# A change to a kernel

A Trainium2 kernel in raw Bass. Each change is traced through the code before it is run; then its result is given, and at the end why.

## The inputs

The reference program's inputs, by name, type and shape:

~~~text
x: float32 [8, 1024, 128]
adj: int32 [8, 1024, 1024]
L0_gnn_W: float32 [256, 128]
L0_gnn_b: float32 [128]
L0_ffn_hl_w: float32 [4, 32, 128]
L0_ffn_hl_b: float32 [4, 32]
L0_ffn_wq: float32 [4, 4, 32, 32]
L0_ffn_wk: float32 [4, 32, 32]
L0_ffn_wv: float32 [4, 32, 32]
L0_ffn_gate_w: float32 [4, 4, 128]
L0_ffn_gate_b: float32 [4, 4]
L0_ffn_ln_g: float32 [32]
L0_ffn_ln_b: float32 [32]
L0_ffn_fc1_w: float32 [32, 32]
L0_ffn_fc1_b: float32 [32]
L0_ffn_fc2_w: float32 [32, 32]
L0_ffn_fc2_b: float32 [32]
L0_ffn_fnorm_g: float32 [32]
L0_ffn_fnorm_b: float32 [32]
L0_ffn_fgate_w: float32 [4, 128]
~~~

## The kernel

This version passes the check below. Parts that the changes do not touch are left out, as marked.

~~~python
import concourse.bass as bass
from concourse import mybir
from contextlib import ExitStack
def build(nc, x, adj, gnn_w, gnn_b, hl_t, hl_brow, hl_bcol, wq_t, wk_t, wv_t, gate_t, gate_b,
          ln_g, ln_b, fc1_t, fc1_b, fc2_t, fc2_b, fn_g, fn_b, fgate_t, out):
    F32, F32R, BF16 = mybir.dt.float32, mybir.dt.float32r, mybir.dt.bfloat16
    U32, I32 = mybir.dt.uint32, mybir.dt.int32
    ALU = mybir.AluOpType
    ACT = mybir.ActivationFunctionType
    AX = mybir.AxisListType
    B, N, C = x.shape
    P = 128
    T = N // P
    NH, NE, D = 4, 4, 32
    TOP = 25
    ROUNDS = -(-(TOP + 1) // 8)
    ZROW = B * N
    NEG = -1.0e30
    HALF = N // 2
    SCALE = float(D) ** 0.5
    EPS1, EPS2 = 1e-5, 1e-8
    LAG = 4
# ... lines 23 to 30 left out
    with ctx:
        sb = lambda name, shape, dt=F32: ctx.enter_context(nc.sbuf_tensor(name, shape, dt))
        sem = lambda name: ctx.enter_context(nc.semaphore(name))
# ... lines 34 to 42 left out
        eps = sb("eps", [P, 2])
# ... lines 44 to 47 left out
        w_hlrep = sb("w_hlrep", [P, NH, 4, D])
        b_hlrow = sb("b_hlrow", [1, NH * D])
        b_hlrep = sb("b_hlrep", [P, NH])
# ... lines 51 to 53 left out
        w_q = sb("w_q", [P, NH * NE, 3, D], F32R)
        w_k = sb("w_k", [P, NH, 3, D], F32R)
        w_v = sb("w_v", [P, NH, D], F32R)
        w_gate = sb("w_gate", [P, NH, NE])
        w_gatex = sb("w_gatex", [P, NH, NE, NE])
        pick = sb("pick", [P, NE])
# ... lines 60 to 63 left out
        cols = {k: sb(k + "_col", [P, 1]) for k in ("ln_g", "ln_b", "fc1_b", "fc2_b", "fn_g", "fn_b")}
        xa = sb("xa", [P, T, C])
        stats = sb("stats", [P, T, 6])
        mv = sb("mv", [P, T, 2])
        rstd = sb("rstd", [P, T])
        xn = sb("xn", [P, T, C])
# ... lines 70 to 79 left out
        xr = sb("xr", [P, T, C])
# ... lines 81 to 83 left out
        x2 = sb("x2", [P, T, C])
        stats2 = sb("stats2", [P, T, 6])
        mv2 = sb("mv2", [P, T, 2])
        rstd2 = sb("rstd2", [P, T])
        xn2 = sb("xn2", [P, T, C])
        xn2_t = sb("xn2_t", [P, N])
        resid = sb("resid", [P, T, NH * D])
        sx_rep = [sb(f"sx_rep{i}", [P, N]) for i in range(2)]
        sx_st = sb("sx_st", [P, N], F32R)
        q_st = [sb(f"q_st{i}", [P, NE, N], F32R) for i in range(2)]
        k_st = [sb(f"k_st{i}", [P, N], F32R) for i in range(2)]
        v_sb = [sb(f"v_sb{i}", [P, T, D]) for i in range(2)]
# ... lines 96 to 101 left out
        o_t = sb("o_t", [P, N])
        den_t = sb("den_t", [P, N])
        lg = sb("lg", [P, T, NE])
        part_lg = sb("part_lg", [P, T, NE, NE])
        rden = sb("rden", [P, T, NE])
        lg_s = sb("lg_s", [P, T, NE])
        lg_e = sb("lg_e", [P, T, NE])
# ... lines 109 to 114 left out
        ty_t, tyc, tsq, trs = (probs_all[:, N * i:N * (i + 1)] for i in range(4))
        ty = xn2[:, :, :].rearrange("p t c -> p (t c)")
        tfx, tr, tz, tfo = o_t[:, :], agg_t[:, :], wmix[:, :], xn_t[:, :]
        tl = sb("tl", [P, 4, T, NH])
        t8 = sb("t8", [P, 3, T])
        tout = tm
        bank = [ctx.enter_context(nc.psum_tensor(f"bank{i}", [P, 512], F32)) for i in range(8)]
        G, MX, ST, PVO, PVD = bank[0:2], bank[2:4], bank[4:6], bank[6], bank[7]
# ... lines 123 to 135 left out
        rows_in = sem("rows_in")
        x2_stored, mix_stored = sem("x2_stored"), sem("mix_stored")
# ... lines 138 to 145 left out
        pre_step = psem("pre_step")
        pre_act = psem("pre_act")
        rank_step = psem("rank_step")
        neigh_dve = psem("neigh_dve")
        post_pe, post_act, post_dve = psem("post_pe"), psem("post_act"), psem("post_dve")
        resid_pe, resid_dve = psem("resid_pe"), psem("resid_dve")
        job_pe = psem("job_pe")
        proj_act, proj_dve = psem("proj_act"), psem("proj_dve")
# ... lines 154 to 156 left out
        st_pe, exp_act, pv_pe = psem("st_pe"), psem("exp_act"), psem("pv_pe")
        out_dve, den_act = psem("out_dve"), psem("den_act")
        gate_dve, gate_act = psem("gate_dve"), psem("gate_act")
        tail_pe, tail_act, tail_dve = psem("tail_pe"), psem("tail_act"), psem("tail_dve")
        end_pe, end_act, end_sp = psem("end_pe"), psem("end_act"), psem("end_sp")
        BARRIER = [(end_pe, go_pe), (end_act, go_act), (end_sp, go_sp)]
        RANK = 2 * ROUNDS + 2
        INDEXED, FLOORED = RANK - 2, RANK - 1
        rank_at = lambda i, step: i * (RANK - 1) + min(step, RANK - 2)
        NORMED = 4
        POST_PE = ["agg0", "agg1", "xn0", "xn1", "h0", "h1", "xt0", "xt1"]
        POST_ACT = ["agg0", "agg1", "xn0", "xn1", "std", "xt0", "xt1"]
        POST_DVE = ["x20", "x21", "stat", "aggr", "rstd", "xn2"]
        at = lambda names, k: names.index(k) + 1
# ... lines 171 to 182 stand in the diff
                      "w0", "mix0", "w1", "mix1"]
        job_at = lambda n, k: JOBS.index((n, k)) + 1
        job_bank = lambda n, k: G[JOBS.index((n, k)) % 2]
        pact_at = lambda n, k: n * len(P_ACT) + P_ACT.index(k) + 1
        pdve_at = lambda n, k: n * len(P_DVE) + P_DVE.index(k) + 1
        gate_at = lambda n, k: n * len(GATE_STEPS) + GATE_STEPS.index(k) + 1
        def job_freed(n, k):
            if k in ("sx0", "sx1", "v"):
                return proj_act, pact_at(n, k)
            if k == "m":
                return mrow_act, n + 1
            if k in GATE:
                return gate_dve, gate_at(n, {"lg": "pl", "row0": "w0", "row1": "w1"}[k])
            return proj_dve, pdve_at(n, k)
        MAXT = [(i, kb, min(512, P * (i + 1) - 512 * kb)) for i in range(T) for kb in range(1 + i // 4)]
# ... lines 198 to 203 stand in the diff
                 for h in "01"]
        T_DVE = [k + h for k in ("y", "yc", "yn", "h1", "h2", "z", "zc", "zn",
# ... lines 206 to 224 stand in the diff
                if mine is BARRIER:
                    e.drain()
                    for end, _ in BARRIER:
# ... lines 228 to 252 left out
        def _(sp):
# ... lines 254 to 268 left out
            def load_adj(b, i):
                if i >= 2:
                    sp.wait_ge(rank_step, rank_at(i - 2, 1))
                sp.dma_start(adj_t[i % 2][:, :], adj_v[b, i]).then_inc(adj_in[i % 2], 16)
            def phase(p, kind=None):
                k = p if kind is None else kind
                pre, post, att, tail = k < B - 1, 0 <= k < B, 1 <= k <= B, k >= LAG
# ... lines 276 to 283 left out
                if tail:
# ... lines 285 to 288 left out
                    wait(sp, x2_stored, 16 * (b + 1))
                    sp.dma_start(tm[:, :, :], mix_d[b]).then_inc(tail_in, 16)
                    sp.dma_start(tx[:, :, :], x2_d[b]).then_inc(tail_in, 16)
                if tail:
                    wait(sp, tail_dve, at(T_DVE, "out1"))
                    sp.dma_start(out_v[b], tout[:, :, :]).then_inc(out_stored, 16)
                if pre:
                    if k == 0:
                        sp.wait_ge(s_zero, 16 * B)
# ... lines 298 to 311 stand in the diff
                    wait(sp, gate_dve, gate_at(NH - 1, "mix1"))
                    sp.dma_start(mix_d[p - 1], mixed[:, :, :, :].rearrange("p t n d -> p t (n d)"))\
                      .then_inc(mix_stored, 16)
                if post:
                    wait(sp, post_dve, at(POST_DVE, "x21"))
                    sp.dma_start(x2_d[p], x2[:, :, :]).then_inc(x2_stored, 16)
            phases(sp, phase, BARRIER[2])
            sp.wait_ge(out_stored, 16 * B)
        @block.gpsimd
        def _(pool):
# ... lines 322 to 337 left out
            for m in (ident, identb):
                pool.affine_select(out=m[:, :], in_=m[:, :], compare_op=ALU.not_equal, fill=1.0,
                                   base=0, pattern=[[-1, P]], channel_multiplier=1).then_inc(s_masks, 1)
            pool.affine_select(out=pick[:, :], in_=pick[:, :], compare_op=ALU.not_equal, fill=1.0,
                               base=0, pattern=[[-D, NE]], channel_multiplier=1).then_inc(s_masks, 1)
            pool.affine_select(out=mask_qk[:, :], in_=mask_qk[:, :], compare_op=ALU.is_ge, fill=NEG,
                               base=0, pattern=[[-1, P]], channel_multiplier=1).then_inc(s_masks, 1)
            pool.affine_select(out=mask_kq[:, :], in_=mask_kq[:, :], compare_op=ALU.is_ge, fill=NEG,
                               base=0, pattern=[[1, P]], channel_multiplier=-1).then_inc(s_masks, 1)
# ... lines 347 to 373 left out
        def _(act):
# ... lines 375 to 379 left out
            for r in range(4):
                q = slice(D * r, D * r + D)
                act.dma_start(b_hlrep[q, :], hl_bcol).then_inc(s_wload2, 16)
                for name, src in (("ln_g", ln_g), ("ln_b", ln_b), ("fc1_b", fc1_b),
                                  ("fc2_b", fc2_b), ("fn_g", fn_g), ("fn_b", fn_b)):
                    act.dma_start(cols[name][q, :], src).then_inc(s_wload2, 16)
            act.wait_ge(s_wload2, 16 * (5 + 4 * 7))
            act.wait_ge(s_const, 3)
            def post(stage):
                if stage == "std":
                    act.wait_ge(post_dve, at(POST_DVE, "aggr"))
                    act.activation(rstd2[:, :], mv2[:, :, 1], ACT.Sqrt, bias=eps[:, 0:1])\
                       .then_inc(post_act, 1)
                    return
                dst = {"agg": agg_t, "xn": xn_t, "xt": xn2_t}[stage]
                for h in range(2):
# ... lines 396 to 422 stand in the diff
                    act.wait_ge(mrow_in, 16 * (b * NH + n))
                act.activation(mrow[:, :], job_bank(n, "m")[0:NE * T, 0:P], ACT.Copy, scale=-1.0)\
                   .then_inc(mrow_act, 1)
            def denominators(n, h):
                act.wait_ge(pv_pe, n * NG + LASTG[h] + 1)
                if h == 0 and n > 0:
                    act.wait_ge(job_pe, job_at(n - 1, "lg"))
                act.activation(den_t[:, h * HALF:(h + 1) * HALF], PVD[:, :], ACT.Copy)\
                   .then_inc(den_act, 1)
# ... lines 432 to 437 stand in the diff
                        denominators(n, 0)
                    w = 512 - STG[g][2]
                    act.wait_ge(st_pe, n * NT + t + 1)
                    if e == 0 and n * NG + g >= 2:
                        act.wait_ge(pv_pe, n * NG + g - 1)
# ... lines 443 to 505 stand in the diff
            phases(act, phase, BARRIER[1])
        @block.tensor
        def _(pe):
            mm = pe.matmul
# ... lines 510 to 512 left out
            pe.wait_ge(s_wready, 1)
            def job(b, n, k, first):
                j = JOBS.index((n, k))
# ... lines 516 to 542 stand in the diff
                g = n * NT + t
                if t == 0:
                    pe.wait_ge(proj_dve, pdve_at(n, f"q{NE - 1}1"))
                if g >= 2:
                    pe.wait_ge(mx_dve, g - 1)
                ps = MX[t % 2]
                diag = P * i // 512 == kb
                last = mm(ps[:, 0:w], q_st[n % 2][0:96, e, i * P:(i + 1) * P],
                          k_st[n % 2][0:96, 512 * kb:512 * kb + w], start=True, stop=not diag)
                if diag:
                    last = mm(ps[:, w - P:w], identb[:, :], mask_qk[:, :], start=False, stop=True)
                last.then_inc(mx_pe, 1)
            def score_tile(b, n, t, k):
# ... lines 556 to 563 left out
                ps = ST[t % 2]
# ... lines 565 to 570 left out
            def values(b, n, g, k):
                h, j, off = STG[g]
                pe.wait_ge(exp_act, n * NT + NE * (g + 1))
                if j == 0 and n + h > 0:
                    pe.wait_ge(out_dve, n * 2 + h)
                    pe.wait_ge(den_act, n * 2 + h)
                for e in range(NE):
                    pr = probs[(NE * g + e) % NP][:, 0:512 - off]
                    q = slice(D * e, D * e + D)
                    mm(PVO[q, off:512], v_sb[n % 2][:, j, :], pr, start=j == 0, stop=g == LASTG[h])
                for e in range(NE):
                    pr = probs[(NE * g + e) % NP][:, 0:512 - off]
                    q = slice(D * e, D * e + D)
                    last = mm(PVD[q, off:512], ones_den[:, :], pr, start=j == 0, stop=g == LASTG[h])
                last.then_inc(pv_pe, 1)
            def max_rows(b, n, first):
                pe.wait_ge(comb_dve, n + 1)
# ... lines 588 to 635 stand in the diff
                if stage == "agg":
                    pe.wait_ge(neigh_dve, T)
                    if k >= 1:
                        pe.wait_ge(comb_dve, NH)
                elif stage == "xn":
                    pe.wait_ge(rows_in, 32 * (b + 1))
                elif stage == "xt":
                    pe.wait_ge(post_dve, at(POST_DVE, "xn2"))
                for h in range(2):
                    if stage in ("xn", "h"):
                        pe.wait_ge(post_act, at(POST_ACT, f"{'agg' if stage == 'xn' else 'xn'}{h}"))
                    if stage == "resid":
                        pe.wait_ge(post_act, at(POST_ACT, f"xt{h}"))
                    for t in range(4):
                        i = 4 * h + t
                        c = slice(i * P, (i + 1) * P)
                        ps = MX[h][:, t * P:(t + 1) * P]
# ... lines 653 to 659 left out
                        else:
                            src = {"agg": agg, "xn": xnr, "xt": xn2}[stage]
                            m = pe.transpose(ps, src[:, i, :], ident[:, :])
                    m.then_inc(resid_pe if stage == "resid" else post_pe, 1)
            def tail(stage):
                c2 = lambda h: slice(int(h) * HALF, (int(h) + 1) * HALF)
                src, w, s, names, key = {
                    "t": (ty, None, tail_dve, T_DVE, "y"),
                    "m1": (ty_t, head_avg, tail_act, T_ACT, "t"),
                    "v1": (tsq, head_avg, tail_act, T_ACT, "sq"),
                    "h1": (tfx, w_fc1, tail_act, T_ACT, "fx"),
                    "h2": (tz, w_fc2, tail_dve, T_DVE, "h1"),
                    "m2": (tz, head_avg, tail_dve, T_DVE, "z"),
                    "v2": (tsq, head_avg, tail_act, T_ACT, "sz"),
                    "lg": (tfo, w_fg, tail_act, T_ACT, "fo"),
                    "rw": (tfo, None, tail_dve, T_DVE, "ls"),
                }[stage]
                for h in "01":
                    pe.wait_ge(s, at(names, key + h))
                    ps = ST[int(h)]
                    for t in range(4):
                        col = (4 * int(h) + t) * P
                        if w is None:
                            m = pe.transpose(ps[:, t * P:(t + 1) * P], src[:, col:col + P], ident[:, :])
                        elif stage == "lg":
                            m = mm(ps[:, t * NH:(t + 1) * NH], src[:, col:col + P], w[:, :],
                                   start=True, stop=True)
                        elif t == 0:
                            m = mm(ps[:, :], w[:, :], src[:, c2(h)], start=True, stop=True)
                    m.then_inc(tail_pe, 1)
# ... lines 690 to 701 left out
        def _(dve):
# ... lines 703 to 718 left out
            for r in range(4):
                q = slice(D * r, D * r + D)
                src = (w_hi if r % 2 == 0 else w_lo)
                for c in range(3):
                    dve.tensor_copy(w_q[q, :, c, :], src[q, 0:16, :].bitcast(F32))
# ... lines 724 to 730 stand in the diff
                dve.wait_ge(s, base + 1)
# ... lines 732 to 737 stand in the diff
                for t in range(T):
                    last = dve.tensor_scalar(dst[:, t, :], src[:, t, :], m[:, t, 0:1], rs[:, t:t + 1],
                                             ALU.subtract, ALU.mult)
                last.then_inc(s, 1)
            def pre(b, k):
# ... lines 743 to 749 stand in the diff
            def rank(b, i, step):
                if step == 0:
                    dve.wait_ge(adj_in[i % 2], (b * (T // 2) + i // 2 + 1) * 16)
                    if i > 0:
                        dve.wait_ge(rank_step, rank_at(i, 0))
                    elif not (isinstance(b, int) and b == 0):
                        dve.wait_ge(pre_step, NORMED + 1)
                    dve.scalar_tensor_tensor(score[:, :], adj_t[i % 2][:, :], 0.0, prio[:, :],
                                             ALU.not_equal, ALU.mult).then_inc(rank_step, 1)
                    return
                dve.wait_ge(rank_step, rank_at(i, step))
                r, what = divmod(step - 1, 2)
                eight = top[:, i, 8 * r:8 * r + 8] if r < ROUNDS else None
                if step == INDEXED:
                    dve.tensor_scalar(index[:, i, :], top[:, i, :], -1.0, float(ZROW),
                                      ALU.mult, ALU.add).then_inc(index_ready, 1)
                elif step == FLOORED:
                    dve.tensor_scalar(floor[:, i:i + 1], top[:, i, TOP:TOP + 1], 0.0, NEG,
                                      ALU.is_gt, ALU.mult).then_inc(rank_step, 1)
                elif what == 0:
                    dve.max(eight, score[:, :]).then_inc(rank_step, 1)
                else:
                    dve.match_replace(score[:, :], eight, score[:, :], 0.0).then_inc(rank_step, 1)
            def neighbours(b, i, step):
                if step == 0:
                    dve.wait_ge(gather_in[i % 2], (b * (T // 2) + i // 2 + 1) * 16 * TOP)
                    dve.tensor_reduce(agg[:, i, :], fetched[i % 2][:, :, :].rearrange("p r c -> p c r"),
                                      AX.X, ALU.max).then_inc(fetched_read, 1)
                else:
# ... lines 779 to 805 stand in the diff
                        src = MX[h][:, :].rearrange("p (t c) -> p t c", c=C)
                        if isinstance(b, int):
                            c = slice(b * D, (b + 1) * D)
# ... lines 809 to 833 stand in the diff
                dve.wait_ge(mx_pe, n * NT + t + 1)
                dst = mx[:, e, i:i + 1] if kb == 0 else mxb[:, e, i - 4:i - 3]
                dve.tensor_reduce(dst, MX[t % 2][:, 0:w], AX.X, ALU.max).then_inc(mx_dve, 1)
            def combine(b, n):
                dve.wait_ge(mx_dve, (n + 1) * NT)
                dve.tensor_tensor(mx[:, :, 4:8], mx[:, :, 4:8], mxb[:, :, :], ALU.max)\
                   .then_inc(comb_dve, 1)
            def outputs(b, n, h):
                c = slice(h * HALF, (h + 1) * HALF)
                dve.wait_ge(pv_pe, n * NG + LASTG[h] + 1)
                dve.scalar_tensor_tensor(o_t[:, c], sx_rep[n % 2][:, c], 0.0, PVO[:, :],
                                         ALU.not_equal, ALU.mult).then_inc(out_dve, 1)
# ... lines 846 to 859 left out
            def gate(b, n, k):
                step = lambda key: gate_at(n, key)
# ... lines 862 to 880 left out
                dve.wait_ge(gate_dve, step("gr"))
                if n == 0 and k != 1:
                    dve.wait_ge(mix_stored, 16 * b)
                for h in range(2):
                    dve.wait_ge(job_pe, job_at(n, f"row{h}"))
                    ts = slice(4 * h, 4 * h + 4)
                    c = slice(h * HALF, (h + 1) * HALF)
                    dve.tensor_tensor(wmix[:, c].rearrange("p (t d) -> p t d", d=D),
                                      job_bank(n, f"row{h}")[:, :].rearrange("p (t d) -> p t d", d=D),
                                      over(gs[:, ts, :].rearrange("p t e -> p (t e)"), [P, 16, D]),
                                      ALU.mult).then_inc(gate_dve, 1)
                    dve.wait_ge(gate_dve, step(f"w{h}"))
                    dve.tensor_reduce(mixed[:, ts, n, :], wmix[:, c]
                                      .rearrange("p (t e d) -> p t d e", e=NE, d=D),
# ... lines 895 to 926 stand in the diff
                psl = lambda h: ST[h][:, 0:4 * NH].rearrange("p (t n) -> p t n", n=NH)
                r4 = lambda a: a.rearrange("p (g d) -> p g d", d=D)
                hs = [slice(0, 4), slice(4, 8)]
                def did(i):
                    i.then_inc(tail_dve, 1)
                def mine(key):
                    dve.wait_ge(tail_dve, at(T_DVE, key))
# ... lines 934 to 937 left out
                elif stage in ("yc", "zc"):
                    for h in "01":
                        dve.wait_ge(tail_pe, at(T_PE, ("m1" if stage == "yc" else "m2") + h))
                        did(dve.tensor_tensor(tyc[:, c2(h)], (ty_t if stage == "yc" else tz)[:, c2(h)],
                                              ST[int(h)][:, :], ALU.subtract))
# ... lines 943 to 963 left out
                elif stage == "out":
# ... lines 965 to 974 left out
                    for h in range(2):
                        dve.wait_ge(tail_pe, at(T_PE, f"rw{h}"))
# ... lines 977 to 980 left out
                    for h in range(2):
                        mine(f"om{h}")
                        did(dve.tensor_tensor(tout[:, hs[h], :], r3(ty, h), tx[:, hs[h], :], ALU.add))
            def phase(p, kind=None):
                k = p if kind is None else kind
                if 1 <= k <= B:
                    attention(p, k)
# ... lines 988 to 997 stand in the diff
            phases(dve, phase, BARRIER)
def kernel(x, adj, L0_gnn_W, L0_gnn_b, L0_ffn_hl_w, L0_ffn_hl_b, L0_ffn_wq, L0_ffn_wk, L0_ffn_wv,
# ... lines 1000 to 1029 left out
~~~

## The check

Each version is built for the chip and then run in the instruction-level simulator with its race detector on. The run must end, and the outputs must be finite and agree with the reference within bounds. A version can fail by a data race, a semaphore race, a deadlock, NaN or inf, wrong values, a read of memory that it has not written, or a refusal by the build. The simulator fills memory that was never written with NaN and refuses most reads of bytes that still belong to an earlier tile.

## Change 1, to the kernel above

~~~diff
--- before.py
+++ after.py
@@ -171,12 +171,23 @@
         LG = NE * NE + NE
         PROJ = ["sx0", "sx1", "k0", "k1", "v"] + [f"q{e}{h}" for e in range(NE) for h in range(2)]
         GATE = ["lg", "row0", "row1"]
-        JOBS = [(0, k) for k in PROJ] + [(0, "m")]
+        JOBS = [(0, k) for k in PROJ] + [(1, k) for k in PROJ] + [(0, "m")]
+        JOB_AT = {-1: {5 * (i // 2) + 1 + 2 * (i % 2): [(1, k)] for i, k in enumerate(PROJ)}}
+        GATE_AT = {"lg": 2, "row0": 4, "row1": 5}
+        MAX_FROM = {0: 0}
         for n in range(NH):
+            JOB_AT[n] = {GATE_AT[k]: [(n - 1, k)] for k in GATE} if n else {}
+            if 0 < n < NH - 1:
+                JOB_AT[n][0] = [(n + 1, "sx0"), (n + 1, "sx1")]
+                for i, k in enumerate(PROJ[2:]):
+                    JOB_AT[n][8 + i] = [(n + 1, k)]
+                MAX_FROM[n] = 8 + len(PROJ)
+            for slot in sorted(JOB_AT[n]):
+                JOBS += JOB_AT[n][slot]
             if n + 1 < NH:
-                JOBS += [(n + 1, k) for k in PROJ] + [(n + 1, "m")]
-            JOBS += [(n, k) for k in GATE]
-        assert len(JOBS) % 2 == 0
+                JOBS += [(n + 1, "m")]
+        JOBS += [(NH - 1, k) for k in GATE]
+        assert len(JOBS) % 2 == 0 and len(set(JOBS)) == len(JOBS)
         P_ACT = ["sxr0", "sx0", "sxr1", "sx1", "k0", "k1", "v"] + PROJ[5:]
         P_DVE = ["sx0", "sx1", "k0", "k1"] + PROJ[5:]
         GATE_STEPS = ["rd", "pl", "sl", "lg", "max", "sub", "sum", "rec", "gs", "gr",
@@ -198,6 +209,8 @@
         STG = [(h, j, P * max(0, j - 4 * h)) for h in range(2) for j in range(4 * (h + 1))]
         NG, NT = len(STG), NE * len(STG)
         assert NT == NE * len(MAXT)
+        max_tiles = lambda n, t: range(*(max(0, NT * (u - MAX_FROM[n]) // (NT - MAX_FROM[n]))
+                                         for u in (t, t + 1))) if n in MAX_FROM else ()
         LASTG = [max(g for g in range(NG) if STG[g][0] == h) for h in range(2)]
         T_PE = [k + h for k in ("t", "m1", "v1", "h1", "h2", "m2", "v2", "lg", "rw") for h in "01"]
         T_ACT = [k + h for k in ("t", "sq", "l1", "s1", "fx", "r1", "r2", "sz", "l2", "s2", "fo", "ex")
@@ -206,19 +219,23 @@
                                  "lm", "ls", "su", "re", "gs", "om", "out") for h in "01"]
         TAIL_PE = ["t", "m1", "v1", "h1", "h2", "m2", "v2", "lg", "rw"]
         TAIL_DVE = ["y", None, "yc", "yn", "h1", "h2", "zc", "zn", "soft", "out"]
-        TAIL_EVERY = NT // len(TAIL_DVE) + 1
+        TAIL_EVERY = 5
         assert TAIL_EVERY * (len(TAIL_DVE) - 1) < NT
         POST_PE_AT = {1: "agg", 3: "xn", 5: "h", 8: "xt", 10: "resid"}
         POST_ACT_AT = {2: "agg", 4: "xn", 7: "std", 9: "xt"}
+        POST_DVE_AT = {6: "x2", 8: "xn2", 11: "resid"}
+        TAIL_ACT_AT = {4: ["t"], 10: ["sq"], 14: ["l1", "s1"], 15: ["fx"], 19: ["r1"], 24: ["r2"],
+                       30: ["sz"], 34: ["l2", "s2"], 35: ["fo"], 40: ["ex"]}
         tile_max = lambda i: [("max", i, s) for s in range(2)]
         tile_rank = lambda i: [("rank", i, s) for s in range(RANK)]
-        rest = NT // 2 - 4
-        GNN = tile_max(0) + [None] * (rest // 2) + tile_max(1) + [None] * (rest - rest // 2)
-        for w in range(1, NH):
-            for i in (0, 1):
-                GNN += tile_max(2 * w + i) + tile_rank(2 * w - 2 + i)
-        GNN += tile_rank(T - 2) + tile_rank(T - 1) + [None] * (NT // 2 - 2 * RANK)
-        assert len(GNN) == (NH + 1) * NT // 2
+        GNN = {-1: tile_max(0) + tile_rank(0) + tile_max(1) + tile_rank(1),
+               0: tile_max(2) + tile_rank(2) + tile_max(3) + tile_rank(3),
+               1: tile_max(4) + tile_rank(4) + tile_max(5),
+               2: tile_max(6) + tile_rank(5) + tile_max(7),
+               3: tile_rank(6) + tile_rank(7)}
+        SPAN = {-1: NT, 0: NT, 1: 30, 2: 30, 3: NT}
+        gnn_steps = lambda w, t: GNN[w][len(GNN[w]) * t // SPAN[w]:len(GNN[w]) * (t + 1) // SPAN[w]]
+        ADJ_LOADS = [(2, 3), (4, 5), (6,), (7,)]
         def phases(e, stages, mine):
             def phase(p, kind=None):
                 stages(p, kind)
@@ -298,14 +315,14 @@
                     wait(sp, pre_step, NORMED)
                     sp.dma_start(table_v[p + 1], xn[:, :, :]).then_inc(table_stored, 16)
                 for n in range(NH + 1):
+                    if pre and n < NH:
+                        for i in ADJ_LOADS[n]:
+                            load_adj(p + 1, i)
                     if n < NH and att:
                         wait(sp, mrow_act, n + 1)
                         sp.dma_start(q_st[n % 2][96:97, :, :].bitcast(F32)
                                      .rearrange("a e (t c) -> a (e t) c", c=P),
                                      mrow[:, :].bitcast(F32)).then_inc(mrow_in, 16)
-                    if pre and n < 3:
-                        for i in (2 * n + 2, 2 * n + 3):
-                            load_adj(p + 1, i)
                 if tail and pre:
                     wait(sp, out_stored, 16 * (p - LAG + 1))
                 if att:
@@ -396,27 +413,24 @@
                     act.wait_ge(post_pe, at(POST_PE, f"{stage}{h}"))
                     act.activation(dst[:, h * HALF:(h + 1) * HALF], MX[h][:, :], ACT.Copy)\
                        .then_inc(post_act, 1)
-            def project(b, n):
-                for h in range(2):
-                    c = slice(h * HALF, (h + 1) * HALF)
-                    act.wait_ge(job_pe, job_at(n, f"sx{h}"))
+            def project(n, key):
+                act.wait_ge(job_pe, job_at(n, key))
+                ps = job_bank(n, key)
+                h = 0 if key == "v" else int(key[-1])
+                c = slice(h * HALF, (h + 1) * HALF)
+                if key[:2] == "sx":
                     for dst in (sx_rep[n % 2], sx_st):
-                        act.activation(dst[:, c], job_bank(n, f"sx{h}")[:, :], ACT.Identity,
-                                       bias=b_hlrep[:, n:n + 1]).then_inc(proj_act, 1)
-                for h in range(2):
-                    c = slice(h * HALF, (h + 1) * HALF)
-                    act.wait_ge(job_pe, job_at(n, f"k{h}"))
-                    act.activation(k_st[n % 2][0:96, c], job_bank(n, f"k{h}")[0:96, :], ACT.Copy)\
-                       .then_inc(proj_act, 1)
-                act.wait_ge(job_pe, job_at(n, "v"))
-                act.activation(v_sb[n % 2][:, :, :], job_bank(n, "v")[:, 0:T * D]
-                               .rearrange("p (t d) -> p t d", d=D), ACT.Copy).then_inc(proj_act, 1)
-                for e in range(NE):
-                    for h in range(2):
-                        c = slice(h * HALF, (h + 1) * HALF)
-                        act.wait_ge(job_pe, job_at(n, f"q{e}{h}"))
-                        act.activation(q_st[n % 2][0:96, e, c], job_bank(n, f"q{e}{h}")[0:96, :],
-                                       ACT.Copy).then_inc(proj_act, 1)
+                        act.activation(dst[:, c], ps[:, :], ACT.Identity, bias=b_hlrep[:, n:n + 1])\
+                           .then_inc(proj_act, 1)
+                elif key == "v":
+                    act.activation(v_sb[n % 2][:, :, :], ps[:, 0:T * D]
+                                   .rearrange("p (t d) -> p t d", d=D), ACT.Copy).then_inc(proj_act, 1)
+                else:
+                    dst = k_st[n % 2][0:96, c] if key[0] == "k" else q_st[n % 2][0:96, int(key[1]), c]
+                    act.activation(dst, ps[0:96, :], ACT.Copy).then_inc(proj_act, 1)
+            def gate(n):
+                act.wait_ge(gate_dve, gate_at(n, "sub"))
+                act.activation(lg_e[:, :, :], lg_s[:, :, :], ACT.Exp).then_inc(gate_act, 1)
             def max_rows(b, n, k):
                 act.wait_ge(job_pe, job_at(n, "m"))
                 if not (k == 1 and n == 0):
@@ -432,6 +446,11 @@
             def exps(b, n, k):
                 for t in range(NT):
                     g, e = divmod(t, NE)
+                    for m, key in JOB_AT[n].get(t, []):
+                        if m == n + 1:
+                            project(m, key)
+                        elif key == "row1":
+                            gate(m)
                     if e == 0 and n == NH - 1 and k < B and g in POST_ACT_AT:
                         post(POST_ACT_AT[g])
                     if t == NE * (LASTG[0] + 2):
@@ -443,63 +462,56 @@
                     act.activation(probs[t % NP][:, 0:w], ST[t % 2][:, 0:w], ACT.Exp, scale=SCALE)\
                        .then_inc(exp_act, 1)
                 denominators(n, 1)
-            def tail(b):
-                h2 = lambda h: slice(int(h) * HALF, (int(h) + 1) * HALF)
-                def step(name, dst, src, func, src_sem, value, **kw):
-                    act.wait_ge(src_sem, value)
-                    act.activation(dst, src, func, **kw).then_inc(tail_act, 1)
-                def deviations(log, power, var):
-                    for h in "01":
-                        step(log, trs[:, h2(h)], ST[int(h)][:, :], ACT.Ln, tail_pe,
-                             at(T_PE, var + h), bias=eps[:, 1:2])
-                    for h in "01":
-                        step(power, trs[:, h2(h)], trs[:, h2(h)], ACT.Exp, tail_act,
-                             at(T_ACT, log + h), scale=-0.5)
-                for h in "01":
-                    step("t", ty_t[:, h2(h)], ST[int(h)][:, :], ACT.Copy, tail_pe, at(T_PE, "t" + h))
-                for h in "01":
-                    step("sq", tsq[:, h2(h)], tyc[:, h2(h)], ACT.Square, tail_dve, at(T_DVE, "yc" + h))
-                deviations("l1", "s1", "v1")
-                for h in "01":
-                    step("fx", tfx[:, h2(h)], ty[:, h2(h)], ACT.Identity, tail_dve,
-                         at(T_DVE, "yn" + h), scale=cols["ln_g"][:, :], bias=cols["ln_b"][:, :])
-                for h in "01":
-                    step("r1", tr[:, h2(h)], ST[int(h)][:, :], ACT.Relu, tail_pe,
-                         at(T_PE, "h1" + h), bias=cols["fc1_b"][:, :])
-                for h in "01":
-                    step("r2", tr[:, h2(h)], ST[int(h)][:, :], ACT.Identity, tail_pe,
-                         at(T_PE, "h2" + h), bias=cols["fc2_b"][:, :])
-                for h in "01":
-                    step("sz", tsq[:, h2(h)], tyc[:, h2(h)], ACT.Square, tail_dve, at(T_DVE, "zc" + h))
-                deviations("l2", "s2", "v2")
-                for h in "01":
-                    step("fo", tfo[:, h2(h)], ty[:, h2(h)], ACT.Identity, tail_dve,
-                         at(T_DVE, "zn" + h), scale=cols["fn_g"][:, :], bias=cols["fn_b"][:, :])
+            def tail(stage):
+                dst, src, func, s, names, key, kw = {
+                    "t": (ty_t, None, ACT.Copy, tail_pe, T_PE, "t", {}),
+                    "sq": (tsq, tyc, ACT.Square, tail_dve, T_DVE, "yc", {}),
+                    "l1": (trs, None, ACT.Ln, tail_pe, T_PE, "v1", {"bias": eps[:, 1:2]}),
+                    "s1": (trs, trs, ACT.Exp, tail_act, T_ACT, "l1", {"scale": -0.5}),
+                    "fx": (tfx, ty, ACT.Identity, tail_dve, T_DVE, "yn",
+                           {"scale": cols["ln_g"][:, :], "bias": cols["ln_b"][:, :]}),
+                    "r1": (tr, None, ACT.Relu, tail_pe, T_PE, "h1", {"bias": cols["fc1_b"][:, :]}),
+                    "r2": (tr, None, ACT.Identity, tail_pe, T_PE, "h2", {"bias": cols["fc2_b"][:, :]}),
+                    "sz": (tsq, tyc, ACT.Square, tail_dve, T_DVE, "zc", {}),
+                    "l2": (trs, None, ACT.Ln, tail_pe, T_PE, "v2", {"bias": eps[:, 1:2]}),
+                    "s2": (trs, trs, ACT.Exp, tail_act, T_ACT, "l2", {"scale": -0.5}),
+                    "fo": (tfo, ty, ACT.Identity, tail_dve, T_DVE, "zn",
+                           {"scale": cols["fn_g"][:, :], "bias": cols["fn_b"][:, :]}),
+                    "ex": (None, None, ACT.Exp, tail_dve, T_DVE, "ls", {}),
+                }[stage]
                 for h in range(2):
-                    ts = slice(4 * h, 4 * h + 4)
-                    step("ex", tl[:, 1, ts, :], tl[:, 0, ts, :], ACT.Exp, tail_dve,
-                         at(T_DVE, f"ls{h}"))
+                    c, ts = slice(h * HALF, (h + 1) * HALF), slice(4 * h, 4 * h + 4)
+                    act.wait_ge(s, at(names, f"{key}{h}"))
+                    if stage == "ex":
+                        act.activation(tl[:, 1, ts, :], tl[:, 0, ts, :], func).then_inc(tail_act, 1)
+                    else:
+                        act.activation(dst[:, c], ST[h][:, :] if src is None else src[:, c], func, **kw)\
+                           .then_inc(tail_act, 1)
             def phase(p, kind=None):
                 k = p if kind is None else kind
-                if 1 <= k <= B:
-                    project(p - 1, 0)
+                att = 1 <= k <= B
+                if att:
+                    for key in PROJ:
+                        project(0, key)
                 if k < B - 1:
                     act.wait_ge(pre_step, 2)
                     act.activation(rstd[:, :], mv[:, :, 1], ACT.Sqrt, bias=eps[:, 0:1])\
                        .then_inc(pre_act, 1)
-                if k >= LAG:
-                    tail(p - LAG)
-                if 1 <= k <= B:
+                for t in range(NT):
+                    if k >= LAG:
+                        for stage in TAIL_ACT_AT.get(t, []):
+                            tail(stage)
+                    if att:
+                        for n, key in JOB_AT[-1].get(t, []):
+                            project(n, key)
+                if att:
                     b = p - 1
                     max_rows(b, 0, k)
                     for n in range(NH):
-                        if n + 1 < NH:
-                            project(b, n + 1)
                         exps(b, n, k)
                         if n + 1 < NH:
                             max_rows(b, n + 1, k)
-                        act.wait_ge(gate_dve, gate_at(n, "sub"))
-                        act.activation(lg_e[:, :, :], lg_s[:, :, :], ACT.Exp).then_inc(gate_act, 1)
+                    gate(NH - 1)
                 elif k == 0:
                     for stage in POST_ACT_AT.values():
                         post(stage)
@@ -516,27 +528,24 @@
                 if j >= 2:
                     pe.wait_ge(*job_freed(*JOBS[j - 2]))
                 return job_bank(n, k)
-            def project(b, n, first):
-                for h in range(2):
-                    ps = job(b, n, f"sx{h}", first)
-                    mm(ps[:, :], w_hlrep[:, n, :, :].rearrange("p r d -> p (r d)"),
-                       xn2_t[:, h * HALF:(h + 1) * HALF], start=True, stop=True).then_inc(job_pe, 1)
-                for h in range(2):
-                    ps = job(b, n, f"k{h}", first)
-                    pe.wait_ge(proj_dve, pdve_at(n, f"sx{h}"))
-                    mm(ps[0:96, :], w_k[:, n, :, :].rearrange("p r d -> p (r d)"),
-                       sx_st[:, h * HALF:(h + 1) * HALF], start=True, stop=True).then_inc(job_pe, 1)
-                ps = job(b, n, "v", first)
-                for t in range(T):
-                    m = mm(ps[:, t * D:(t + 1) * D], sx_st[:, t * P:(t + 1) * P], w_v[:, n, :],
+            def project(b, n, key):
+                ps = job(b, n, key, False)
+                h = 0 if key == "v" else int(key[-1])
+                c = slice(h * HALF, (h + 1) * HALF)
+                if key[:2] == "sx":
+                    m = mm(ps[:, :], w_hlrep[:, n, :, :].rearrange("p r d -> p (r d)"), xn2_t[:, c],
+                           start=True, stop=True)
+                elif key == "v":
+                    for t in range(T):
+                        m = mm(ps[:, t * D:(t + 1) * D], sx_st[:, t * P:(t + 1) * P], w_v[:, n, :],
+                               start=True, stop=True)
+                else:
+                    if key[0] == "k":
+                        pe.wait_ge(proj_dve, pdve_at(n, f"sx{h}"))
+                    w = w_k[:, n, :, :] if key[0] == "k" else w_q[:, n * NE + int(key[1]), :, :]
+                    m = mm(ps[0:96, :], w.rearrange("p r d -> p (r d)"), sx_st[:, c],
                            start=True, stop=True)
                 m.then_inc(job_pe, 1)
-                for e in range(NE):
-                    for h in range(2):
-                        ps = job(b, n, f"q{e}{h}", first)
-                        mm(ps[0:96, :], w_q[:, n * NE + e, :, :].rearrange("p r d -> p (r d)"),
-                           sx_st[:, h * HALF:(h + 1) * HALF], start=True, stop=True)\
-                            .then_inc(job_pe, 1)
             def max_tile(b, n, t, k):
                 e, m = divmod(t, len(MAXT))
                 i, kb, w = MAXT[m]
@@ -588,48 +597,55 @@
                 ps = job(b, n, "m", first)
                 pe.transpose(ps[0:NE * T, 0:P], mx[:, :, :].rearrange("p e t -> p (e t)"), ident[:, :])\
                   .then_inc(job_pe, 1)
-            def gate(b, n, first):
-                pe.wait_ge(out_dve, n * 2 + 2)
-                pe.wait_ge(den_act, n * 2 + 2)
-                ps = job(b, n, "lg", first)
-                for t in range(T):
-                    q = LG * t
-                    mm(ps[:, q:q + NE * NE], o_t[:, t * P:(t + 1) * P],
-                       w_gatex[:, n, :, :].rearrange("p g e -> p (g e)"), start=True, stop=True)
-                    m = mm(ps[:, q + NE * NE:q + LG], den_t[:, t * P:(t + 1) * P], pick[:, :],
-                           start=True, stop=True)
-                m.then_inc(job_pe, 1)
-                for h in range(2):
-                    ps = job(b, n, f"row{h}", first)
+            def gate(b, n, key):
+                if key == "lg":
+                    pe.wait_ge(out_dve, n * 2 + 2)
+                    pe.wait_ge(den_act, n * 2 + 2)
+                    ps = job(b, n, key, False)
+                    for t in range(T):
+                        q = LG * t
+                        mm(ps[:, q:q + NE * NE], o_t[:, t * P:(t + 1) * P],
+                           w_gatex[:, n, :, :].rearrange("p g e -> p (g e)"), start=True, stop=True)
+                        m = mm(ps[:, q + NE * NE:q + LG], den_t[:, t * P:(t + 1) * P], pick[:, :],
+                               start=True, stop=True)
+                else:
+                    h = int(key[-1])
+                    ps = job(b, n, key, False)
                     for t in range(4):
                         m = pe.transpose(ps[:, t * P:(t + 1) * P],
                                          o_t[:, h * HALF + t * P:h * HALF + (t + 1) * P], ident[:, :])
-                    m.then_inc(job_pe, 1)
+                m.then_inc(job_pe, 1)
             def attention(b, k):
-                first = False
-                project(b, 0, first)
+                for key in PROJ:
+                    project(b, 0, key)
                 for t in range(NT):
                     if k >= LAG and t % TAIL_EVERY == TAIL_EVERY - 1:
                         tail(TAIL_PE[t // TAIL_EVERY])
+                    for n, key in JOB_AT[-1].get(t, []):
+                        project(b, n, key)
                     max_tile(b, 0, t, k)
                 if k >= LAG:
                     pe.wait_ge(tail_dve, at(T_DVE, "om1"))
-                max_rows(b, 0, first)
+                max_rows(b, 0, False)
                 for n in range(NH):
-                    if n + 1 < NH:
-                        project(b, n + 1, first)
                     for t in range(NT):
+                        for m, key in JOB_AT[n].get(t, []):
+                            if m == n + 1:
+                                project(b, m, key)
+                            else:
+                                gate(b, m, key)
                         if n == NH - 1 and k < B and t % NE == 0 and t // NE in POST_PE_AT:
                             post(b + 1, k, POST_PE_AT[t // NE])
                         score_tile(b, n, t, k)
-                        if n + 1 < NH:
-                            max_tile(b, n + 1, t, k)
+                        for m in max_tiles(n, t):
+                            max_tile(b, n + 1, m, k)
                         if t % NE == NE - 1 and t >= 2 * NE - 1:
                             values(b, n, t // NE - 1, k)
                     values(b, n, NG - 1, k)
                     if n + 1 < NH:
-                        max_rows(b, n + 1, first)
-                    gate(b, n, first)
+                        max_rows(b, n + 1, False)
+                for key in GATE:
+                    gate(b, NH - 1, key)
             def post(b, k, stage):
                 if stage == "resid" and k >= LAG:
                     return
@@ -724,7 +740,7 @@
                     dve.tensor_copy(w_k[q, :, c, :], src[q, 16:20, :].bitcast(F32))
                 last = dve.tensor_copy(w_v[q, :, :], src[q, 20:24, :].bitcast(F32))
             last.then_inc(s_wready, 1)
-            def normalise(src, st, m, rs, dst, s, base, std_act, std_value):
+            def moments(src, st, m, s, base):
                 for t in range(T):
                     last = dve.bn_stats(st[:, t, :], src[:, t, :])
                 last.then_inc(s, 1)
@@ -732,6 +748,7 @@
                 for t in range(T):
                     last = dve.bn_aggr(m[:, t, :], st[:, t, :])
                 last.then_inc(s, 1)
+            def normalise(src, m, rs, dst, s, base, std_act, std_value):
                 dve.wait_ge(std_act, std_value)
                 dve.reciprocal(rs[:, :], rs[:, :]).then_inc(s, 1)
                 dve.wait_ge(s, base + 3)
@@ -743,7 +760,8 @@
                 dve.wait_ge(x_in, 16 * (b + 1))
                 if k >= 0:
                     dve.wait_ge(table_stored, 16 * b)
-                normalise(xa, stats, mv, rstd, xn, pre_step, 0, pre_act, 1)
+                moments(xa, stats, mv, pre_step, 0)
+                normalise(xa, mv, rstd, xn, pre_step, 0, pre_act, 1)
                 if k >= 0:
                     dve.tensor_scalar(prio[:, :], prio[:, :], float(-N), None, ALU.add)\
                        .then_inc(pre_step, 1)
@@ -779,27 +797,30 @@
                     dve.wait_ge(fetched_read, b * T + i + 1)
                     dve.tensor_scalar(agg[:, i, :], agg[:, i, :], floor[:, i:i + 1], None, ALU.max)\
                        .then_inc(neigh_dve, 1)
-            def gnn_step(p, k, s):
-                if GNN[s] is not None:
-                    what, i, r = GNN[s]
-                    if what == "max" and 0 <= k < B:
-                        neighbours(p, i, r)
-                    elif what == "rank" and k < B - 1:
-                        rank(p + 1, i, r)
-            def post(b, k, resids):
-                for h in range(2):
-                    dve.wait_ge(post_pe, at(POST_PE, f"h{h}"))
-                    if h == 0:
-                        dve.wait_ge(rows_in, 32 * (b + 1))
-                        if k >= 1:
-                            dve.wait_ge(x2_stored, 16 * b)
-                    ts = slice(4 * h, 4 * h + 4)
-                    dve.scalar_tensor_tensor(x2[:, ts, :], MX[h][:, :].rearrange("p (t c) -> p t c", c=C),
-                                             0.0, xr[:, ts, :], ALU.max, ALU.add).then_inc(post_dve, 1)
-                dve.wait_ge(post_dve, at(POST_DVE, "x21"))
-                normalise(x2, stats2, mv2, rstd2, xn2, post_dve, at(POST_DVE, "x21"),
-                          post_act, at(POST_ACT, "std"))
-                if resids:
+            def gnn_step(p, k, item):
+                what, i, r = item
+                if what == "max" and 0 <= k < B:
+                    neighbours(p, i, r)
+                elif what == "rank" and k < B - 1:
+                    rank(p + 1, i, r)
+            def post(b, k, stage):
+                base = at(POST_DVE, "x21")
+                if stage == "x2":
+                    for h in range(2):
+                        dve.wait_ge(post_pe, at(POST_PE, f"h{h}"))
+                        if h == 0:
+                            dve.wait_ge(rows_in, 32 * (b + 1))
+                            if k >= 1:
+                                dve.wait_ge(x2_stored, 16 * b)
+                        ts = slice(4 * h, 4 * h + 4)
+                        dve.scalar_tensor_tensor(x2[:, ts, :],
+                                                 MX[h][:, :].rearrange("p (t c) -> p t c", c=C), 0.0,
+                                                 xr[:, ts, :], ALU.max, ALU.add).then_inc(post_dve, 1)
+                    dve.wait_ge(post_dve, base)
+                    moments(x2, stats2, mv2, post_dve, base)
+                elif stage == "xn2":
+                    normalise(x2, mv2, rstd2, xn2, post_dve, base, post_act, at(POST_ACT, "std"))
+                elif k < LAG:
                     for h in range(2):
                         dve.wait_ge(resid_pe, h + 1)
                         ts = slice(4 * h, 4 * h + 4)
@@ -809,25 +830,19 @@
                         else:
                             c = bass.ds(b * D, D)
                         dve.tensor_copy(resid[:, ts, c], src[:, :, c]).then_inc(resid_dve, 1)
-            def project(b, n):
-                for h in range(2):
-                    c = slice(h * HALF, (h + 1) * HALF)
-                    dve.wait_ge(proj_act, pact_at(n, f"sx{h}"))
-                    dve.tensor_tensor(sx_st[64:128, c], sx_rep[n % 2][64:128, c],
-                                      sx_st[64:128, c].bitcast(F32), ALU.subtract).then_inc(proj_dve, 1)
-                for h in range(2):
-                    c = slice(h * HALF, (h + 1) * HALF)
-                    dve.wait_ge(proj_act, pact_at(n, f"k{h}"))
-                    dve.tensor_tensor(k_st[n % 2][32:64, c], job_bank(n, f"k{h}")[32:64, :],
-                                      k_st[n % 2][32:64, c].bitcast(F32), ALU.subtract)\
-                       .then_inc(proj_dve, 1)
-                for e in range(NE):
-                    for h in range(2):
-                        c = slice(h * HALF, (h + 1) * HALF)
-                        dve.wait_ge(proj_act, pact_at(n, f"q{e}{h}"))
-                        dve.tensor_tensor(q_st[n % 2][64:96, e, c], job_bank(n, f"q{e}{h}")[64:96, :],
-                                          q_st[n % 2][64:96, e, c].bitcast(F32), ALU.subtract)\
-                           .then_inc(proj_dve, 1)
+            def project(n, key):
+                if key == "v":
+                    return
+                c = slice(int(key[-1]) * HALF, (int(key[-1]) + 1) * HALF)
+                dve.wait_ge(proj_act, pact_at(n, key))
+                q, full, dst = {
+                    "s": (slice(64, 128), sx_rep[n % 2][:, c], sx_st[:, c]),
+                    "k": (slice(32, 64), job_bank(n, key)[:, :], k_st[n % 2][:, c]),
+                    "q": (slice(64, 96), job_bank(n, key)[:, :],
+                          q_st[n % 2][:, int(key[1]) if key[0] == "q" else 0, c]),
+                }[key[0]]
+                dve.tensor_tensor(dst[q], full[q], dst[q].bitcast(F32), ALU.subtract)\
+                   .then_inc(proj_dve, 1)
             def max_tile(b, n, t):
                 e, m = divmod(t, len(MAXT))
                 i, kb, w = MAXT[m]
@@ -895,32 +910,38 @@
                                       AX.X, ALU.add).then_inc(gate_dve, 1)
             def attention(p, k):
                 b = p - 1
-                project(b, 0)
+                for key in PROJ:
+                    project(0, key)
                 if k < B - 1:
                     pre(p + 1, k)
                 for t in range(NT):
                     if k >= LAG and t % TAIL_EVERY == 0:
                         tail(p - LAG, TAIL_DVE[t // TAIL_EVERY])
+                    for n, key in JOB_AT[-1].get(t, []):
+                        project(n, key)
                     max_tile(b, 0, t)
-                    if t % 2:
-                        gnn_step(p, k, t // 2)
+                    for item in gnn_steps(-1, t):
+                        gnn_step(p, k, item)
                 combine(b, 0)
                 for n in range(NH):
-                    if n + 1 < NH:
-                        project(b, n + 1)
                     for t in range(NT):
-                        if n + 1 < NH:
-                            max_tile(b, n + 1, t)
-                        if t % 2:
-                            gnn_step(p, k, (n + 1) * NT // 2 + t // 2)
+                        for m, key in JOB_AT[n].get(t, []):
+                            if m == n + 1:
+                                project(m, key)
+                            elif key == "row1":
+                                gate(b, m, k)
+                        for m in max_tiles(n, t):
+                            max_tile(b, n + 1, m)
+                        for item in gnn_steps(n, t):
+                            gnn_step(p, k, item)
                         if t == NE * (LASTG[0] + 2):
                             outputs(b, n, 0)
-                            if n == NH - 1 and k < B:
-                                post(p, k, k < LAG)
+                        if n == NH - 1 and k < B and t % NE == 0 and t // NE in POST_DVE_AT:
+                            post(p, k, POST_DVE_AT[t // NE])
                     if n + 1 < NH:
                         combine(b, n + 1)
                     outputs(b, n, 1)
-                    gate(b, n, k)
+                gate(b, NH - 1, k)
             def tail(b, stage):
                 c2 = lambda h: slice(int(h) * HALF, (int(h) + 1) * HALF)
                 r3 = lambda t_, h: t_[:, c2(h)].rearrange("p (t c) -> p t c", c=C)
@@ -988,10 +1009,12 @@
                     return
                 if k < 1:
                     pre(p + 1, k)
-                    for s in range(len(GNN)):
-                        gnn_step(p, k, s)
+                    for w in GNN:
+                        for item in GNN[w]:
+                            gnn_step(p, k, item)
                 if k == 0:
-                    post(p, k, True)
+                    for stage in POST_DVE_AT.values():
+                        post(p, k, stage)
                 if k > B:
                     for stage in TAIL_DVE:
                         tail(p - LAG, stage)
~~~

### Trace

1. Inventory.
- JOBS/JOB_AT/GATE_AT/MAX_FROM: new order of PSUM jobs on `G` (banks 0 and 1), and of `job_pe` values.
- max_tiles: moves max tiles on `MX`.
- TAIL_EVERY, TAIL_ACT_AT, POST_DVE_AT: stage timing on `ST`, `MX`, `tail_*`, `post_*`.
- GNN/SPAN/ADJ_LOADS: rank, gather-max and `adj_in` order.
- SP: `load_adj` moves ahead of the `mrow` DMA.
- ACT: `project`, `gate` and `tail` split per key and interleaved (`sx_rep`, `sx_st`, `k_st`, `q_st`, `v_sb`, `lg_e`).
- PE: the same for `project` and `gate`.
- DVE: `normalise` split into `moments` and `normalise`; `post`, `project` and `gate` interleaved.

2. Job order by hand. PROJ has 5+8 = 13 keys. Indices 0..12 are head 0, 13..25 head 1, 26 is (0,"m"). JOB_AT[0] is empty, so 27 is (1,"m"). JOB_AT[1] sorted: slot 0 gives 28 = (2,"sx0"), 29 = (2,"sx1"); slots 2, 4, 5 give 30 = (0,"lg"), 31 and 32 = the rows; slots 8..18 give 33..43; 44 = (2,"m"). Window 2 gives 45, 46 = (3,"sx0"), (3,"sx1"), 47..49 = gate 1, 50..60, 61 = (3,"m"). Window 3 gives 62..64 and the end 65..67. The total is 68, which is even and distinct. PE issues in that order: `max_rows(b, 0)` follows all of PROJ 1, and window 3 starts with gate 2. Counts agree with `job_at`.

3. Can the gate in a later window deadlock? Job 32 (row1) waits job 30 freed, `gate_dve` "pl". DVE reaches gate 0 at slot 5 of window 1; PE issues lg at 2, row0 at 4, and then row1 after "pl". ACT runs `gate(m)` at slot 5, needing "sub" from the same DVE call. Job 33 (k0) waits row0 freed, "w0", which DVE issues in that call. ACT's `denominators(1, 0)` at t=20 waits `job_at(0, "lg")`, already issued. No cycle.

4. Tail pacing. PE stages fall at t = 4, 9, ..., 44; DVE at 0, 5, ..., 45. First: y at DVE 0, t at PE 4, ACT "t" at 4. Middle: r1 at ACT 19 follows PE h1 at 19; DVE h1 at 20 feeds PE h2 at 24. Last: zn at DVE 35, fo at ACT 35, lg at PE 39, soft at DVE 40 with ex at ACT 40, rw at PE 44, out at DVE 45. Projection slots 1, 3, 6, ..., 31 are the same on all three engines. Producers precede consumers throughout; 5*9 = 45 is below 48.

5. max_tiles. For n=0, MAX_FROM 0 gives one tile per t. For n=1, 2, MAX_FROM = 21: t=20 gives range(0,0), t=21 gives 48*1//27 = 1 so tile 0, t=47 ends at 48. PE and DVE use the same function. Head 2's last q job is at slot 18, before 21, and `max_tile` waits `pdve_at(n, "q31")` at its t=0. Closed for both order and data.

6. ADJ_LOADS. Tiles 2 and 3 need `rank_at(0, 1)` and `rank_at(1, 1)`, which lie in window -1, before `mrow_act` 1. Tiles 4 and 5 need ranks 2 and 3, in window 0. Tile 6 needs rank 4's first step, in window 1; tile 7 needs rank 5's, in window 2. SP's next wait is never one that those DVE steps depend on. SPAN 30 makes t≥30 slices empty, and t=29 ends the list. The unseen gather lines on the Pool queue cannot be checked.

7. Buffers reused by early projection. Head 2 writes `k_st[0]`, `q_st[0]`, `v_sb[0]`, `sx_rep[0]` and the single `sx_st` during window 1. For `sx_st`, the head 1 readers are PE jobs up to 25; ACT writes after `job_pe` 29 or 30, and the Trainium skill (tensor engine) says matmuls complete in program order, so those reads are over. `q_st[0]` and `k_st[0]` are read by PE score and max tiles of head 0, issued before the k and q jobs. `v_sb[0]`'s last PE reader is `values(b, 0, NG - 1)`, before window 1. These close on `act.wait_ge(job_pe, job_at(n, key))`.

8. `sx_rep[0]` has another reader, on DVE: `outputs` runs `dve.scalar_tensor_tensor(o_t[:, c], sx_rep[n % 2][:, c], 0.0, PVO[:, :], ...).then_inc(out_dve, 1)`. For n=0, h=1 it reads columns 512..1023 (taking HALF = 512). Its place is the end of window 0: `combine(b, n + 1)` and then `outputs(b, n, 1)`, so `comb_dve` reaches 2 before `out_dve` reaches 2. The writer is ACT, at slot 0 of window 1: `project(2, "sx1")` writes `sx_rep[0][:, 512:1024]`. Is there a chain from `out_dve` = 2 to that write?

9. Follow every wait ahead of the write. ACT waits `job_pe` ≥ 30 for (2,"sx1"). On PE, job 29 waits `job_freed(*JOBS[27])` = (1,"m"), that is `mrow_act` ≥ 2. Job 28 waits (0,"m"), `mrow_act` ≥ 1. `mrow_act` 2 comes from ACT after `job_pe` of (1,"m"), whose PE `max_rows` waits `comb_dve` ≥ 2. That increment belongs to `combine(b, 1)`, which stands ahead of `outputs(b, 0, 1)` on DVE. From window 0 on, ACT's own other waits are `st_pe`, `pv_pe`, and `mrow_in` in `max_rows`; SP's `mrow_in` DMA rests on `mrow_act`. None carries `out_dve` 2.

10. Do later waits help? PE waits `out_dve` ≥ n*2+2 in the `lg` job at slot 2, after jobs 28 and 29 were issued. `values(b, 1, 0)` waits `out_dve` ≥ 2 at t=7, also later. ACT reaches `gate(0)`, hence `gate_dve` "sub", only at slot 5. `score_tile`'s unseen lines run after the slot-0 jobs in PE's loop. The removed code had ACT's `act.wait_ge(gate_dve, gate_at(n, "sub"))` at the end of window n, before `project(b, n + 2)`; that ordered DVE's outputs before the overwrite. The move takes this order away.

11. Half 0 of the same buffer: `outputs(b, 0, 0)` increments `out_dve` to 1, and `values` of head 0 with h=1, j=0 waits `out_dve` ≥ 1 on PE, before job 28. That half is ordered. Window 2 repeats the fault: (3,"sx1") is job 46, it waits job 44 = (2,"m"), `mrow_act` 3, which rests on `combine(b, 2)`, ahead of `outputs(b, 1, 1)` reading `sx_rep[1]`. Head 1's early write in window -1 follows the phase's start, where the printed BARRIER code stands between phases.

12. Remaining places. `o_t` is rewritten by `outputs(b, 1, 0)` at t=20, after DVE's own gate 0 waited for row0 and row1, so PE's reads are done. `den_t` half 0 waits the lg job; half 1 follows that on ACT. `lg_e` is written only after "sub". The `post` split keeps `moments` ahead of `normalise`, with the "stat" and "aggr" counts unchanged; DVE x2 at group 6 follows PE's "h" at 5, and ACT's "std" at 7 precedes xn2 at 8.

13. Weighing. No deadlock, refusal or unwritten read was found. The unordered pair on `sx_rep[0][:, 512:1024]` (DVE read in `outputs(b, 0, 1)`, ACT write for head 2) exists in each attention phase, whatever the timing. In time the read probably starts first, so values could come out right; a detector that goes by semaphore order should still report it. Forecast: a data race on `sx_rep`.

Verdict before the run: it fails with a data race (chance of passing: 10 in 100).

### Result

The version failed with a data race.

~~~text
RaceCondition: Single-core race (core 0)
WRITE(sx_rep0) without proper synchronization with prior op READ(sx_rep0) which is DVE instruction #495, but this WRITE is only synchronized with DVE instructions through #494.
Prior Instruction I-17264 : DVE TensorScalarPtr wait:S[pv_pe]>=12 out=[dt.float32@o_t_set+512:[[1024, 128], [1, 512]]] in=[dt.float32@sx_rep0_set+512:[[1024, 128], [1, 512]], 0, dt.float32@bank6_set:[[512, 128], [1, 512]]] op0=AluOpType.not_equal reverse0=False op1=AluOpType.mult reverse1=False apply_transpose=False is_tensor_scalar_addr=False is_scalar_tensor_tensor=True is_tensor_tensor_scan=False negate_second_output=False  update:S[out_dve]++1
Current Instruction I-3950 : ACT Activation wait:S[job_pe]>=30 out=[dt.float32@sx_rep0_set+512:[[1024, 128], [1, 512]]] in=[dt.float32@bank1_set:[[512, 128], [1, 512]], dt.float32@b_hlrep_set+2:[[4, 128], [1, 1]], 1, 0] func=ActivationFunctionType.Identity  update:S[proj_act]++1
~~~

## Trying a fix

Steps 8 to 10 found this fault. I-17264 is `outputs(b, 0, 1)`, raising `out_dve` to 2; I-3950 is ACT's `project(2, "sx1")`, holding only `job_pe` 30. DVE #494 is known, #495 is not. The repair owes ACT an `out_dve` wait, also for head 3.

~~~diff
--- before.py
+++ after.py
@@ -420,4 +420,6 @@
                 c = slice(h * HALF, (h + 1) * HALF)
                 if key[:2] == "sx":
+                    if n >= 2:
+                        act.wait_ge(out_dve, 2 * n - 3 + h)
                     for dst in (sx_rep[n % 2], sx_st):
                         act.activation(dst[:, c], ps[:, :], ACT.Identity, bias=b_hlrep[:, n:n + 1])\
~~~

Half h of head n - 2 is read before `out_dve` reaches 2 * (n - 2) + h + 1, so heads 2 and 3 wait for 2 and 4 on half 1. DVE raises these before entering the window that needs the write, and `pv_pe` 12 and 24 rest on work that ACT and PE issued earlier; no cycle forms. No space is added. A second fault in the left-out Pool or score lines, hidden by the first, is the main risk. Chance of passing: 84 in 100.

The patched version passed the check.

The pass confirms that the missing order was ACT against DVE's last read of `sx_rep`; the patched version was not run on a chip. The patch cures the fault for heads 2 and 3 and keeps the new schedule. The half 0 waits, for 1 and 3, repeat an order that `values` already gave through PE. What is given up is the overlap of ACT's half 1 write with that read. No second fault showed.

## Why change 1 failed

The deciding rule is from the Trainium skill's overview: engines run independently, and only semaphores order one against another. Before the change, ACT's wait for "sub" at the end of each window protected these lines, because DVE ran that gate after `outputs`. On a chip an overlap could corrupt the read; the read likely starts first, but nothing guarantees it (not run).

The trace in hindsight. The forecast was right, and steps 8 to 10 decided it. Recounted: 68 jobs, (2,"sx1") at index 29, NG 12, first max tile of windows 1 and 2 at slot 21. All hold.

Step 7 left DVE's in-place subtract out of the head 1 readers of `sx_st`; the `proj_dve` wait of the k jobs orders it before job 28. Step 6 left the Pool gather unseen, step 10 mentioned unseen `score_tile` lines without needing them, and step 11 rested partly on barrier lines only partly printed.

Step 11's second pair, (3,"sx1") against `outputs(b, 1, 1)`, stands in the failing version; the patched version orders it by the wait for 4. The pass shows no deadlock, refusal or wrong value in the rest of the schedule under this check.

To carry over. When work that refills a buffer is moved ahead of a wait, list every engine that reads the old contents. For each, check that the writer's remaining semaphore chain reaches that read itself, or something ordered after its completion, and not merely an earlier instruction on the same engine.
